# A change to a kernel

A Trainium2 kernel in Tile for eight cores. Each change is traced through the code before it is run; then its result is given, and at the end why.

## The reference

~~~python
import numpy as np
import jax
import jax.numpy as jnp
def _softmax(x, axis=-1):
    return jax.nn.softmax(x, axis=axis)
def _gelu(x):
    return jax.nn.gelu(x, approximate=True)
def _silu(x):
    return jax.nn.silu(x)
def _sigmoid(x):
    return jax.nn.sigmoid(x)
def _layernorm(x, axis=-1, eps=1e-05):
    m = jnp.mean(x, axis=axis, keepdims=True)
    v = jnp.var(x, axis=axis, keepdims=True)
    return (x - m) / jnp.sqrt(v + eps)
def _scatter_add(tgt, idx, src, axis=0):
    return tgt.at[idx].add(src)
def _segment_sum(src, seg, n):
    return jax.ops.segment_sum(src, seg, n)
kernel_name = 'mk_seq_postln_d1_jaxref_r8_5776bb'
def setup_float32(seed: int=0):
    np.random.seed(seed)
    _w = jnp.asarray
    def _L0_attn_setup():
        import jax, jax.numpy as jnp
        import numpy as np
        EMBED_DIM = 128
        VALUE_DIM = 256
        NUM_HEADS = 8
        KEY_DIM = EMBED_DIM // NUM_HEADS
        HEAD_DIM = VALUE_DIM // NUM_HEADS
        EPS = 1e-05
        B, S = (2, 256)
        def _xavier(k, shape, gain):
            a = gain * np.sqrt(6.0 / (shape[0] + shape[1]))
            return jax.random.uniform(k, shape, jnp.float32, -a, a)
        def _rel_pos(slen):
            lin = jnp.linspace(0.0, 1.0, KEY_DIM // 2)
            angle = jnp.repeat(1.0 / 10000.0 ** lin, 2)
            decay = jnp.log1p(-2.0 ** (-5.0 - jnp.arange(NUM_HEADS, dtype=jnp.float32)))
            idx = jnp.arange(slen, dtype=jnp.float32)
            sin = jnp.sin(idx[:, None] * angle[None, :])
            cos = jnp.cos(idx[:, None] * angle[None, :])
            diff = idx[:, None] - idx[None, :]
            m = jnp.where(diff[None] >= 0, jnp.exp(diff[None] * decay[:, None, None]), 0.0)
            m = m / jnp.sqrt(m.sum(-1, keepdims=True))
            return (sin, cos, m)
        def _rotate_every_two(x):
            x1 = x[..., ::2]
            x2 = x[..., 1::2]
            return jnp.stack((-x2, x1), axis=-1).reshape(x.shape)
        key = jax.random.key(0)
        ks = jax.random.split(key, 6)
        g = 2.0 ** (-2.5)
        return {'x': jax.random.normal(ks[0], (B, S, EMBED_DIM), jnp.float32), 'wq': _xavier(ks[1], (EMBED_DIM, EMBED_DIM), g), 'wk': _xavier(ks[2], (EMBED_DIM, EMBED_DIM), g), 'wv': _xavier(ks[3], (EMBED_DIM, VALUE_DIM), g), 'wg': _xavier(ks[4], (EMBED_DIM, VALUE_DIM), g), 'wo': _xavier(ks[5], (VALUE_DIM, EMBED_DIM), 1.0)}
    _L0_attn_in = _L0_attn_setup()
    def _L0_ffn_setup():
        import jax, jax.numpy as jnp
        import numpy as np
        E = 8
        H = 128
        F = 128
        K = 2
        B, T = (2, 128)
        key = jax.random.key(0)
        k1, k2, k3, k4 = jax.random.split(key, 4)
        return {'hidden_states': jax.random.normal(k1, (B, T, H), dtype=jnp.float32), 'router_weight': jax.random.normal(k2, (E, H), dtype=jnp.float32), 'gate_up_proj': jax.random.normal(k3, (E, 2 * F, H), dtype=jnp.float32), 'down_proj': jax.random.normal(k4, (E, H, F), dtype=jnp.float32)}
    _L0_ffn_in = _L0_ffn_setup()
    _d = {'L0_attn_x': _L0_attn_in['x'], 'L0_attn_wq': _L0_attn_in['wq'], 'L0_attn_wk': _L0_attn_in['wk'], 'L0_attn_wv': _L0_attn_in['wv'], 'L0_attn_wg': _L0_attn_in['wg'], 'L0_attn_wo': _L0_attn_in['wo'], 'L0_ffn_router_weight': _L0_ffn_in['router_weight'], 'L0_ffn_gate_up_proj': _L0_ffn_in['gate_up_proj'], 'L0_ffn_down_proj': _L0_ffn_in['down_proj']}
    _x0 = _d['L0_attn_x']
    _d['L0_attn_x'] = jax.random.normal(jax.random.fold_in(jax.random.key(0), 1), (8, 1024, 128), dtype=_x0.dtype)
    del _x0
    return _d
def reference_float32(L0_attn_x, L0_attn_wq, L0_attn_wk, L0_attn_wv, L0_attn_wg, L0_attn_wo, L0_ffn_router_weight, L0_ffn_gate_up_proj, L0_ffn_down_proj):
    def _L0_attn_ref(x, wq, wk, wv, wg, wo):
        import jax, jax.numpy as jnp
        import numpy as np
        EMBED_DIM = 128
        VALUE_DIM = 256
        NUM_HEADS = 8
        KEY_DIM = EMBED_DIM // NUM_HEADS
        HEAD_DIM = VALUE_DIM // NUM_HEADS
        EPS = 1e-05
        B, S = (2, 256)
        def _xavier(k, shape, gain):
            a = gain * np.sqrt(6.0 / (shape[0] + shape[1]))
            return jax.random.uniform(k, shape, jnp.float32, -a, a)
        def _rel_pos(slen):
            lin = jnp.linspace(0.0, 1.0, KEY_DIM // 2)
            angle = jnp.repeat(1.0 / 10000.0 ** lin, 2)
            decay = jnp.log1p(-2.0 ** (-5.0 - jnp.arange(NUM_HEADS, dtype=jnp.float32)))
            idx = jnp.arange(slen, dtype=jnp.float32)
            sin = jnp.sin(idx[:, None] * angle[None, :])
            cos = jnp.cos(idx[:, None] * angle[None, :])
            diff = idx[:, None] - idx[None, :]
            m = jnp.where(diff[None] >= 0, jnp.exp(diff[None] * decay[:, None, None]), 0.0)
            m = m / jnp.sqrt(m.sum(-1, keepdims=True))
            return (sin, cos, m)
        def _rotate_every_two(x):
            x1 = x[..., ::2]
            x2 = x[..., 1::2]
            return jnp.stack((-x2, x1), axis=-1).reshape(x.shape)
        b, s, _ = x.shape
        sin, cos, mask = _rel_pos(s)
        q = x @ wq
        k = x @ wk * KEY_DIM ** (-0.5)
        v = x @ wv
        g = x @ wg
        q = q.reshape(b, s, NUM_HEADS, KEY_DIM).transpose(0, 2, 1, 3)
        k = k.reshape(b, s, NUM_HEADS, KEY_DIM).transpose(0, 2, 1, 3)
        qr = q * cos + _rotate_every_two(q) * sin
        kr = k * cos + _rotate_every_two(k) * sin
        vr = v.reshape(b, s, NUM_HEADS, HEAD_DIM).transpose(0, 2, 1, 3)
        qk = jnp.einsum('bhik,bhjk->bhij', qr, kr) * mask[None]
        denom = jnp.clip(jnp.abs(jax.lax.stop_gradient(qk).sum(-1, keepdims=True)), 1.0, None)
        qk = qk / denom
        out = jnp.einsum('bhij,bhjd->bihd', qk, vr)
        out = out * jax.lax.rsqrt(jnp.mean(out * out, axis=-1, keepdims=True) + EPS)
        out = out.reshape(b, s, VALUE_DIM)
        out = jax.nn.silu(g) * out
        return out @ wo
    def _L0_ffn_ref(hidden_states, router_weight, gate_up_proj, down_proj):
        import jax, jax.numpy as jnp
        import numpy as np
        E = 8
        H = 128
        F = 128
        K = 2
        B, T = (2, 128)
        b, t, h_dim = hidden_states.shape
        h = hidden_states.reshape(-1, h_dim)
        logits = h @ router_weight.T
        probs = jax.nn.softmax(logits, axis=-1)
        top_v, top_i = jax.lax.top_k(probs, K)
        top_v = top_v / top_v.sum(axis=-1, keepdims=True)
        combine = (jax.nn.one_hot(top_i, E, dtype=top_v.dtype) * top_v[..., None]).sum(axis=1)
        combine = combine.T
        def body(acc, xs):
            gu, dp, w = xs
            gate, up = jnp.split(h @ gu.T, 2, axis=-1)
            out = jax.nn.silu(gate) * up @ dp.T
            return (acc + w[:, None] * out, None)
        acc0 = jnp.zeros_like(h)
        final, _ = jax.lax.scan(body, acc0, (gate_up_proj, down_proj, combine))
        return final.reshape(b, t, h_dim)
    x = L0_attn_x
    x = _layernorm(x + _L0_attn_ref(x, L0_attn_wq, L0_attn_wk, L0_attn_wv, L0_attn_wg, L0_attn_wo), axis=-1)
    x = _layernorm(x + _L0_ffn_ref(x, L0_ffn_router_weight, L0_ffn_gate_up_proj, L0_ffn_down_proj), axis=-1)
    return x
_drawn_inputs = setup_float32
def setup_float32(seed=0):
    import zlib
    import numpy as np
    out = dict(_drawn_inputs(seed))
    spreads = {}
    factors = {}
    for name, (base, spread) in spreads.items():
        noise = np.random.default_rng([zlib.crc32(name.encode()), seed]).standard_normal(out[name].shape)
        drawn = base * np.exp(spread * noise) if base else spread * noise
        out[name] = jnp.asarray(drawn.astype(out[name].dtype))
    for name, factor in factors.items():
        out[name] = (out[name] * factor).astype(out[name].dtype)
    return out
def setup_inputs():
    return {k: jnp.asarray(v).astype(jnp.bfloat16) for k, v in setup_float32(0).items()}
def reference(**inputs):
    out = reference_float32(**{k: v.astype(jnp.float32) for k, v in inputs.items()})
    return jax.tree.map(lambda v: v.astype(jnp.bfloat16), out)
~~~

## The kernel

This version passes the check below. Parts that the changes do not touch are left out, as marked.

~~~python
from collections import defaultdict
import ml_dtypes
import numpy as np
from concourse import bass, mybir
A = mybir.AluOpType
F = mybir.ActivationFunctionType
AX = mybir.AxisListType
bf = mybir.dt.bfloat16
f32 = mybir.dt.float32
i32 = mybir.dt.int32
u32 = mybir.dt.uint32
S, D, NH, KD, HD = 1024, 128, 8, 16, 32
NC_, G, GT = 8, 4, 256
EPS = 1e-5
def input_shard_spec():
    return {"L0_attn_x": (("core_a", "core_b", "hbm"), None, None)}
def _tables():
    lin = np.linspace(0.0, 1.0, KD // 2, dtype=np.float32)
    ang = np.repeat((1.0 / np.float32(10000.0) ** lin).astype(np.float32), 2).astype(np.float64)
    pos = np.arange(S, dtype=np.float64)
    ld = np.log1p(-(2.0 ** (-5.0 - np.arange(NH, dtype=np.float64))))
    cos, sin = np.cos(pos[:, None] * ang), np.sin(pos[:, None] * ang)
    sgn = np.where(np.arange(KD) % 2 == 0, -1.0, 1.0)
    norm = np.cumsum(np.exp(pos[:, None] * ld[None, :]), axis=0)
    qs = np.exp((pos[:, None] - S / 2) * ld) / np.sqrt(norm)
    ks = np.exp(-(pos[:, None] - S / 2) * ld) * KD**-0.5
    q = np.stack([cos[:, None, :] * qs[:, :, None], (sin * sgn)[:, None, :] * qs[:, :, None]], axis=2)
    q = q.reshape(S, 2, 128).transpose(2, 1, 0)
    k = np.stack([cos[:, None, :] * ks[:, :, None], (sin * sgn)[:, None, :] * ks[:, :, None]], axis=1)
    k = k.reshape(NC_, 128, 256).transpose(1, 0, 2)
    b = ml_dtypes.bfloat16
    return np.ascontiguousarray(q).astype(b), np.ascontiguousarray(k).astype(b)
def _consts():
    b = ml_dtypes.bfloat16
    eye = np.eye(128)
    tri = (np.arange(128)[:, None] <= np.arange(128)[None, :]).astype(np.float64)
    cen = eye - 1.0 / 128
    blk = (np.arange(128)[:, None] // 32 == np.arange(4)[None, :]).astype(np.float64)
    ones = np.ones((128, 1))
    return np.concatenate([eye, tri, cen, blk, blk / 32, ones], axis=1).astype(b)
def _sel():
    s = np.zeros((8, 10, 128))
    for h in range(8):
        s[h, h // 4, (h % 4) * 32 : (h % 4) * 32 + 32] = 1
        s[h, 2 + h] = 1
    return s.astype(ml_dtypes.bfloat16)
BA = [[68963.586, 25236.944, 7006.621, 24554.486], [37839.032, 16923.122, -1080.615, -44170.724], [36384.983, 22676.653, 19782.807, 19445.44]]
BM = [27863.216, 23139.639, 6842.299, 4783.428]
WINDOW = 0
HOT, MARGIN = 11849.736, 441.013
PREP, PREP2, PREP3 = 53920.212, 19581.169, 23484.552
ENG = {'K2_0': 'A', 'guT0': 'A', 'guT1': 'A', 'guT2': 'A', 'guT3': 'A', 'hT0': 'A', 'hT1': 'A', 'hT2': 'A', 'kr0': 'V', 'kr1': 'V', 'kr3': 'V', 'kr7': 'V', 'mine11': 'V', 'rT2': 'A', 'rT3': 'A', 'up01': 'A', 'up02': 'A', 'up10': 'A', 'up11': 'A', 'up13': 'A', 'up20': 'A', 'up30': 'A', 'up32': 'A', 'up33': 'A', 'wT1': 'A', 'wb00': 'V', 'wb01': 'V', 'wb02': 'V', 'wb20': 'V', 'wb32': 'V', 'wb33': 'V', 'xT0': 'A', 'xT1': 'A', 'xT2': 'A'}
WPE = ()
ROOT = (3,)
PARTS = [1, 1, 1, 2]
TICK, COLS, PHASE = 3413.0, 3060, 1813.0
DVE_MASK = [(2, 3), (2,), (0, 1, 2, 3), (0, 1, 2)]
POOL_W = [(0,), (3,), (3,), (0,)]
class Plan:
    CROSS = {"PE": 197, "V": 160, "A": 185, "P": 260, "D": 0}
    def __init__(self, banks):
        self.ops, self.banks = [], banks
    def op(self, eng, dur, reads, writes, fn, prio=0.0):
        pe = dur if eng == "PE" else None
        dur = pe[0] + 0.5 * pe[1] if pe else dur
        self.ops.append(dict(i=len(self.ops), e=eng, d=dur, pe=pe, r=list(reads), w=list(writes), fn=fn, p=prio, deps=set(), succ=set()))
    def solve(self):
        window = WINDOW
        ops = self.ops
        writers, readers = defaultdict(list), defaultdict(list)
        users = defaultdict(set)
        for o in ops:
            for b in o["r"]:
                o["deps"].update(writers[b])
                readers[b].append(o["i"])
            for b in o["w"]:
                o["deps"].update(readers[b])
                o["deps"].update(writers[b])
                if readers[b]:
                    writers[b], readers[b] = [], []
                writers[b].append(o["i"])
            for b in o["r"] + o["w"]:
                if b[0] == "#":
                    users[b].add(o["i"])
            o["deps"].discard(o["i"])
        for o in ops:
            for j in o["deps"]:
                ops[j]["succ"].add(o["i"])
        rank = [0.0] * len(ops)
        for o in reversed(ops):
            t = 0.0
            for j in o["succ"]:
                t = max(t, rank[j] + self.lat(o, ops[j]))
            rank[o["i"]] = t + o["d"]
        fin, free = {}, defaultdict(float)
        left = {b: set(u) for b, u in users.items()}
        held, slots = {}, [(0.0, ())] * self.banks
        ndeps = [len(o["deps"]) for o in ops]
        ready = {o["i"]: 0.0 for o in ops if not o["deps"]}
        order, ticks, last = [], defaultdict(float), {}
        while ready:
            best = {}
            for i, t in ready.items():
                o = ops[i]
                need = [b for b in o["w"] if b[0] == "#" and b not in held]
                if need:
                    if len(slots) < len(need):
                        continue
                    t = max(t, sorted(slots)[len(need) - 1][0])
                t = max(t, free[o["e"]])
                for b in o["r"] + o["w"]:
                    if b in last and last[b][0] != o["e"]:
                        t = max(t, last[b][1])
                best.setdefault(o["e"], []).append((t, i))
# ... lines 115 to 123 left out
            del ready[i]
            extra = [last[b][2] for b in o["r"] + o["w"] if b in last and last[b][0] != o["e"]]
            for b in o["w"]:
                if b[0] == "#" and b not in held:
                    held[b] = True
                    slot = min(slots)
                    slots.remove(slot)
# ... lines 131 to 133 left out
            if o["e"] == "PE":
                gap = t - free["PE"] - 60
                while free["PE"] > 0 and gap > 0:
                    n = 256 * self.cycle(ticks, t - gap)
                    if gap < n:
# ... lines 139 to 184 left out
    def cycle(self, ticks, t):
        k = int((t + PHASE) // TICK)
        if ticks[k - 1] < COLS:
            return 0.835
        return 0.42 if ticks[k - 2] < COLS else 0.52
    def lat(self, a, b):
        if a["e"] == b["e"]:
            return {"PE": 0.0, "V": 127.0, "A": 130.0, "P": 60.0}.get(a["e"], 0.0)
        return self.CROSS.get(a["e"], 0)
def ps(n):
    return 1.042 * n + 68
def fast(n):
    return 0.52 * n + 68
def act(n):
    return 0.833 * n + 52
def pool(n):
    return 2.02 * n + 106
def mm(*n):
    return (sum(28.0 for k in n if k < 64), sum(k for k in n if k >= 64), sum(n))
def kernel(tc, ins, outs):
    nc = tc.nc
    V, SC, P, T = nc.vector, nc.scalar, nc.gpsimd, nc.tensor
# ... lines 207 to 212 left out
    iota_d = nc.inline_tensor(np.tile(np.arange(8, dtype=np.float32), (128, 1)), name="iota_c")
    with (
        tc.sbuf_pool(name="one", bufs=1) as one,
        tc.tile_pool(name="dr", bufs=1, space=bass.MemoryType.DRAM) as dr,
        tc.psum_pool(name="pst", bufs=1) as pst,
        tc.psum_pool(name="ps", bufs=6) as ps_pool,
    ):
        xs = one.tile([128, NC_, 128], bf, name="xs")
        cst = one.tile([128, 393], bf, name="cst")
        sel = one.tile([8, 10, 128], bf, name="sel")
        W = one.tile([128, 512], bf, name="W")
        wg = one.tile([128, 2, 128], bf, name="wg")
        wq = one.tile([128, 128], bf, name="wq")
        qtab = one.tile([128, 2, S], bf, name="qtab")
        ktab = one.tile([128, NC_, 256], bf, name="ktab")
        gu = one.tile([128, 16, 128], bf, name="gu")
        dn = one.tile([128, 8, 128], bf, name="dn")
        wo = one.tile([128, 2, 128], bf, name="wo")
        rw = one.tile([8, 128], bf, name="rw")
        iota = one.tile([128, 8], f32, name="iota")
# ... lines 233 to 257 left out
        identt = one.tile([128, 128], bf, name="identt")
# ... lines 259 to 262 left out
        zero = one.tile([128, 512], bf, name="zero")
        V.memset(zero[:], 0.0)
        v = one.tile([128, NC_, NH, 33], bf, name="v")
        V.memset(v[:, :, :, 32:33], 1.0)
        mhalf = one.tile([128, 2], f32, name="mhalf")
        V.memset(mhalf[:], -0.5)
        warm = one.tile([128, 1], f32, name="warm")
        epst = one.tile([128, 1], f32, name="epst")
        V.memset(epst[:], EPS)
        SC.activation(warm[:], zero[:, 0:1], F.Silu)
        def sb(shape, dt, name):
            return one.tile(shape, dt, name=name)
# ... lines 275 to 281 left out
        dnTc = sb([128, 8, 128], bf, "dnTc")
        Q2 = sb([128, 2, S], bf, "Q2")
        K2 = sb([128, 2, S], bf, "K2")
        kr = sb([128, NC_, NH, 2, KD], bf, "kr")
        kprod = sb([128, NC_, 2, 128], bf, "kprod")
        sgT = sb([128, 2, S], bf, "sgT")
        sm = [[sb([128, 2, 2, 128], bf, f"sm{g}_{r}") for r in range(4)] for g in range(G)]
        stb = [sb([128, 2, 33], bf, f"stb{i}") for i in range(NC_)]
        kb = [sb([128, 2, 4], bf, f"kb{i}") for i in range(NC_)]
        hT = sb([128, S], bf, "hT")
        wdr = [dr.tile([8, GT], bf, name=f"wdr{g}") for g in range(G)]
# ... lines 293 to 295 left out
        st = pst.tile([128, 512], f32, name="st_bank")[:, 0:66].rearrange("p (t d) -> p t d", t=2)
        plan = Plan(6)
        tiles = {}
        def bank(name, shape, dt):
            if name not in tiles:
                tiles[name] = ps_pool.tile(shape, dt, name="p_" + name[1:], tag="b")
            return tiles[name]
        def move(eng, n, dst, src):
            return (fast(n), lambda: V.tensor_copy(dst(), src())) if eng == "V" else (act(n), lambda: SC.copy(dst(), src()))
        def mop(key, n, reads, writes, dst, src, pr):
            eng = ENG.get(key, "V")
            d, fn = move(eng, n, dst, src)
            plan.op(eng, d, reads, writes, fn, pr)
# ... lines 309 to 315 left out
        wp = pst.tile([128, 512], f32, name="wp")
        def fill(n):
            for _ in range(n):
                T.matmul(wp[:, 0:256], lhsT=zero[:, 0:128], rhs=zero[:, 0:256], start=True, stop=True)
        def warmup():
            fill(4)
# ... lines 322 to 332 left out
        def make_xT(g, pr):
            def tr():
                p_ = bank(f"#xT{g}", [128, 2, 128], bf)
                for c in range(2):
                    T.transpose(p_[:, c], xs[:, 2 * g + c], ident)
            op("PE", mm(128, 128), [f"xs{g}", "ident"], [f"#xT{g}"], tr, pr)
            mop(
                f"xT{g}", 256, [f"#xT{g}"], [f"xT{g}"],
                lambda: xT[:, g * GT : g * GT + GT].rearrange("p (c t) -> p c t", c=2), lambda: tiles[f"#xT{g}"][:], pr,
            )
        def prep_router():
            def a1():
                T.transpose(bank("#rw", [128, 8], bf)[:], rw[:], ident[0:8, 0:8])
            op("V", 105, ["cst"], ["cx0"], lambda: V.tensor_copy(cx[:, 0:128], cen), PREP2)
            op("PE", mm(8), ["rw", "ident"], ["#rw"], a1, PREP2)
            op("V", 75, ["#rw"], ["rwT"], lambda: V.tensor_copy(rwT[:], tiles["#rw"][:]), PREP2)
            op("PE", mm(8), ["rwT", "cst"], ["#rwc"], lambda: T.matmul(bank("#rwc", [128, 8], f32)[:], lhsT=cen, rhs=rwT[:], start=True, stop=True), PREP2)
            op("V", 77, ["#rwc"], ["cx1"], lambda: V.tensor_scalar(cx[:, 128:136], tiles["#rwc"][:], 0.5, None, A.mult), PREP2)
            op("V", 77, ["#rwc", "cx1"], ["rw_lo"], lambda: V.scalar_tensor_tensor(cx[:, 136:144], tiles["#rwc"][:], 0.5, cx[:, 128:136], A.mult, A.subtract), PREP2)
            def a2():
                for k in range(2):
                    T.transpose(bank("#woT", [128, 2, 128], bf)[:, k], wo[:, k], ident)
            op("PE", mm(128, 128), ["wo", "ident"], ["#woT"], a2, PREP2)
            op("V", fast(256), ["#woT"], ["woT"], lambda: V.tensor_copy(woT[:], tiles["#woT"][:]), PREP2)
            def a3():
                pr = bank("#wr", [128, 2, 136], f32)
                for k in range(2):
                    T.matmul(pr[:, k], lhsT=woT[:, k], rhs=cx[:, 0:136], start=True, stop=False)
                    T.matmul(pr[:, k, 128:136], lhsT=woT[:, k], rhs=cx[:, 136:144], start=False, stop=True)
            op("PE", mm(136, 136, 8, 8), ["woT", "cx0", "cx1", "rw_lo"], ["#wr"], a3, PREP2)
            op("V", ps(272), ["#wr"], ["wo_c"], lambda: V.tensor_copy(wo_c[:, :, 0:136], tiles["#wr"][:]), PREP2)
# ... lines 364 to 366 left out
        def prep_experts():
            for b in range(4):
                def tr(b=b):
                    p_ = bank(f"#ew{b}", [128, 4, 128], bf)
                    for i in range(4):
                        T.transpose(p_[:, i], gu[:, b * 4 + i], ident)
# ... lines 373 to 377 left out
            for b in range(2):
                def tr(b=b):
                    p_ = bank(f"#ed{b}", [128, 4, 128], f32)
                    for i in range(4):
                        T.matmul(p_[:, i], lhsT=dn[:, b * 4 + i], rhs=cen, start=True, stop=True)
                op("PE", mm(128, 128, 128, 128), ["dn", "cst"], [f"#ed{b}"], tr, PREP3)
                op("A", act(512), [f"#ed{b}"], [f"dnT{b}"], lambda b=b: SC.activation(dnTc[:, b * 4 : b * 4 + 4], tiles[f"#ed{b}"][:], F.Copy, scale=0.5), PREP3)
        def project(g, pr):
            gs = slice(g * GT, g * GT + GT)
            xt, half = f"xT{g}", g // 2
            for nm, w0, need in (("k", 0, ["wk", "wk2"]), ("v", 256, ["wv"])):
                def kv(nm=nm, w0=w0):
                    p1 = bank(f"#{nm}{g}", [128, 2, 256], f32)
                    for cc in range(2):
                        c = 2 * g + cc
                        T.matmul(p1[:, cc], lhsT=xT[:, c * 128 : c * 128 + 128], rhs=W[:, w0 : w0 + 256], start=True, stop=True)
                op("PE", mm(256, 256), [xt] + need, [f"#{nm}{g}"], kv, pr)
            op(
# ... lines 396 to 407 left out
            for cc in range(2):
                c = 2 * g + cc
                def dup(c=c):
                    a0, a1 = (
                        kprod[:, c, s].rearrange("p (h d) -> p h d", h=NH).unsqueeze(2).to_broadcast([128, NH, 2, KD]) for s in range(2)
                    )
                    (V if ENG.get(f"kr{c}") == "V" else P).tensor_tensor(kr[:, c], a0, a1, A.add)
                eng = ENG.get(f"kr{c}", "P")
                op(eng, pool(256) if eng == "P" else fast(256), [f"kprod{g}"], [f"kr{c}"], dup, pr)
            def qm():
                p_ = bank(f"#q{g}", [128, 2, GT], f32)
                for t in range(2):
                    T.matmul(p_[:, t], lhsT=Wq2[:, t].rearrange("p h s d -> p (h s d)"), rhs=xT[:, gs], start=True, stop=True)
            op("PE", mm(512), [xt, "Wq2"], [f"#q{g}"], qm, pr)
            op(
                "V", ps(512), [f"#q{g}", f"qtab{half}"], [f"Q2_{g}"],
                lambda: V.tensor_tensor(Q2[:, :, gs], tiles[f"#q{g}"][:], qtab[:, :, gs], A.mult), pr,
            )
            def gm():
                p_ = bank(f"#g{g}", [128, 2, GT], f32)
                for t in range(2):
                    T.matmul(p_[:, t], lhsT=wg[:, t], rhs=xT[:, gs], start=True, stop=True)
            op("PE", mm(512), [xt, "wg"], [f"#g{g}"], gm, pr)
            op("A", act(512), [f"#g{g}"], [f"sgT{g}"], lambda: SC.activation(sgT[:, :, gs], tiles[f"#g{g}"][:], F.Silu), pr)
            def kt():
                pk = bank(f"#kT{g}", [128, 2, 2, 128], bf)
                for cc in range(2):
                    for t in range(2):
                        T.transpose(pk[:, t, cc], kr[:, 2 * g + cc, 4 * t : 4 * t + 4].rearrange("p h s d -> p (h s d)"), ident)
# ... lines 437 to 441 left out
        def scores(g, pr):
            for r2 in range(2):
                def sc(r2=r2):
                    tl = [bank(f"#s{g}{r}", [128, 2, 2, 128], f32) for r in (2 * r2, 2 * r2 + 1)]
                    for cc in range(2):
                        sl = slice((2 * g + cc) * 128, (2 * g + cc) * 128 + 128)
                        for t in range(2):
                            for r, s_ in zip((2 * r2, 2 * r2 + 1), tl):
                                rows = slice(32 * r, 32 * r + 32)
                                T.matmul(
                                    s_[:, cc, t], lhsT=K2[rows, t, sl], rhs=Q2[rows, t, sl], start=True, stop=True, tile_position=(32 * r, 0)
                                )
                op(
                    "PE", (40.0, 540, 256), [f"K2_{g}", f"Q2_{g}"], [f"#s{g}{2 * r2}", f"#s{g}{2 * r2 + 1}"], sc, pr
                )
            for r in range(4):
                def views(r=r):
                    return (a[:].rearrange("p c t i -> p (c t) i") for a in (sm[g][r], tiles[f"#s{g}{r}"]))
                if r in DVE_MASK[g]:
                    def mask(views=views):
                        mv, sv = views()
                        V.tensor_tensor(mv, sv, tri.unsqueeze(1).to_broadcast([128, 4, 128]), A.mult)
                    op("V", ps(512), [f"#s{g}{r}", "cst"], [f"sm{g}{r}"], mask, pr)
                else:
                    def evac(views=views):
                        mv, sv = views()
                        SC.copy(mv, sv)
                    def tria(views=views):
                        mv, _ = views()
                        P.affine_select(
                            mv, mv, pattern=[[0, 4], [1, 128]], compare_op=A.is_ge, fill=0.0, base=0, channel_multiplier=-1
                        )
                    op("A", act(512), [f"#s{g}{r}"], [f"su{g}{r}"], evac, pr)
                    op("P", 579, [f"su{g}{r}"], [f"sm{g}{r}"], tria, pr)
            cs = [(cc, 2 * g + cc, slice((2 * g + cc) * 128, (2 * g + cc) * 128 + 128), slice(cc * 128, cc * 128 + 128)) for cc in range(2)]
            for cc, c, sl, ol in cs:
                if c == NC_ - 1:
                    continue
                def stm(c=c):
                    if c == 0:
                        T.matmul(st.rearrange("p t d -> p (t d)"), lhsT=ident, rhs=zero[:, 0:66], start=True, stop=True)
                    for t in range(2):
                        for r in range(4):
                            T.matmul(
                                st[32 * r : 32 * r + 32, t],
                                lhsT=kr[:, c, 4 * t + r].rearrange("p s d -> p (s d)"),
                                rhs=v[:, c, 4 * t + r],
                                start=False,
                                stop=True,
                                skip_group_check=True,
                                tile_position=(0, 32 * r),
                            )
                op("PE", (165.0, 0, 60), [f"kr{c}", f"v{c}", "ident"], ["st"], stm, pr)
                op("V", 133, ["st"], [f"stb{c + 1}"], lambda c=c: V.tensor_copy(stb[c + 1][:], st), pr)
                op(
                    "V", 77, ["st", "cst"], [f"kb{c + 1}"],
                    lambda c=c: V.tensor_tensor(
                        kb[c + 1][:],
                        st[:, :, 32:33].to_broadcast([128, 2, 4]),
                        blk4.unsqueeze(1).to_broadcast([128, 2, 4]),
                        A.mult,
                    ), pr,
                )
            sms = [f"sm{g}{r}" for r in range(4)]
            vs = [f"v{2 * g}", f"v{2 * g + 1}"]
            stbs = [f"stb{c}" for c in (2 * g, 2 * g + 1) if c]
            kbs = [f"kb{c}" for c in (2 * g, 2 * g + 1) if c]
            def avm():
                av = bank(f"#av{g}", [128, 2, GT], f32)
                for cc, c, sl, ol in cs:
                    for t in range(2):
                        for r in range(4):
                            rows = slice(32 * r, 32 * r + 32)
                            if c > 0:
                                T.matmul(
                                    av[rows, t, ol],
                                    lhsT=stb[c][rows, t, 0:32],
                                    rhs=Q2[rows, t, sl],
                                    start=True,
                                    stop=False,
                                    tile_position=(32 * r, 32 * r),
                                    skip_group_check=True,
                                )
                        for r in range(4):
                            T.matmul(
                                av[32 * r : 32 * r + 32, t, ol],
                                lhsT=v[:, c, 4 * t + r, 0:32],
                                rhs=sm[g][r][:, cc, t],
                                start=(c == 0),
                                stop=True,
                                tile_position=(0, 32 * r),
                                skip_group_check=True,
                            )
            op("PE", (420.0, 1024, 640), sms + vs + stbs + [f"Q2_{g}"], [f"#av{g}"], avm, pr)
            def rsm():
                stat = bank(f"#stat{g}", [128, 2, 2, NH], f32)
                T.matmul(stat[:].rearrange("p c k h -> p (c k h)"), lhsT=ident, rhs=zero[:, 0:32], start=True, stop=False)
                for cc, c, sl, ol in cs:
                    for t in range(2):
                        if c > 0:
                            T.matmul(stat[:, cc, 0, 4 * t : 4 * t + 4], lhsT=Q2[:, t, sl], rhs=kb[c][:, t], start=False, stop=False)
                        for r in range(4):
                            h = 4 * t + r
                            T.matmul(stat[:, cc, 0, h : h + 1], lhsT=sm[g][r][:, cc, t], rhs=ones, start=False, stop=False)
            op("PE", (680.0, 0, 60), sms + kbs + [f"Q2_{g}", "cst"], [f"#stat{g}"], rsm, pr)
            gs = slice(g * GT, g * GT + GT)
            sq, g1 = sb([128, 2, GT], bf, f"sq{g}"), sb([128, 2, GT], bf, f"g1{g}")
            op("A", act(512), [f"#av{g}"], [f"sq{g}"], lambda: SC.activation(sq[:], tiles[f"#av{g}"][:], F.Square), pr)
            op(
                "V", ps(512), [f"#av{g}", f"sgT{g}"], [f"g1{g}"],
                lambda: V.tensor_tensor(g1[:], tiles[f"#av{g}"][:], sgT[:, :, gs], A.mult), pr,
            )
            def ssm():
                stat = tiles[f"#stat{g}"]
                for cc in range(2):
                    for t in range(2):
                        T.matmul(
                            stat[:, cc, 1, 4 * t : 4 * t + 4],
                            lhsT=sq[:, t, cc * 128 : cc * 128 + 128],
                            rhs=blkm,
                            start=False,
                            stop=(cc == 1 and t == 1),
                        )
            op("PE", (90.0, 0, 16), [f"sq{g}", "cst"], [f"#stat{g}"], ssm, pr)
            return g1
        def attend(g, g1, pr):
            a, tt = sb([128, 2, NH], f32, f"den{g}"), sb([128, 2, NH], f32, f"tt{g}")
            y, u, rr = sb([128, 2, NH], f32, f"rs_y{g}"), sb([128, 2, NH], f32, f"rs_a{g}"), sb([128, 2, NH], bf, f"rs_r{g}")
            k = f"rs{g}"
            op("A", 66, [f"#stat{g}"], [f"den{g}"], lambda: SC.activation(a[:], tiles[f"#stat{g}"][:, :, 0], F.Square, scale=EPS**0.5), pr)
            op(
                "V", 85, [f"#stat{g}", f"den{g}"], [k],
                lambda: V.scalar_tensor_tensor(tt[:], a[:], EPS, tiles[f"#stat{g}"][:, :, 1], A.max, A.add), pr,
            )
            op("V", 77, [k], [k], lambda: V.tensor_scalar(y[:].bitcast(i32), tt[:].bitcast(i32), -0.5, float(0x5F3759DF), A.mult, A.add), pr)
            for it in range(2):
                op("V", 85, [k], [k], lambda: V.scalar_tensor_tensor(u[:], y[:], -0.5, tt[:], A.mult, A.mult), pr)
                op("V", 85, [k], [k], lambda: V.tensor_tensor(u[:], u[:], y[:], A.mult), pr)
                op(
                    "V", 85, [k], [k],
                    lambda it=it: V.scalar_tensor_tensor(rr[:] if it else y[:], u[:], 1.5, y[:], A.add, A.mult), pr,
                )
            def trr():
                p_ = bank(f"#rT{g}", [8, 2, 128], bf)
                for cc in range(2):
                    T.transpose(p_[:, cc], rr[:, cc], ident)
            rT = sb([8, 2, 128], bf, f"rT{g}")
            op("PE", mm(128, 128), [k, "ident"], [f"#rT{g}"], trr, pr)
            mop(f"rT{g}", 256, [f"#rT{g}"], [f"rT{g}"], lambda: rT[:], lambda: tiles[f"#rT{g}"][:], pr)
            def rbm():
                p_ = bank(f"#rb{g}", [128, 2, GT], f32)
                for t in range(2):
                    T.matmul(p_[:, t], lhsT=sel[:, t], rhs=rT[:].rearrange("e c t -> e (c t)"), start=True, stop=True)
            op("PE", (0.0, 512, 32), [f"rT{g}", "sel"], [f"#rb{g}"], rbm, pr)
            gT = sb([128, 2, GT], bf, f"gT{g}")
            op("V", ps(512), [f"#rb{g}", f"g1{g}"], [f"gT{g}"], lambda: V.tensor_tensor(gT[:], g1[:], tiles[f"#rb{g}"][:], A.mult), pr)
            def zm():
                pz = bank(f"#z{g}", [128, 2, 144], f32)
                for cc in range(2):
                    c = 2 * g + cc
                    lx = xT[:, c * 128 : c * 128 + 128]
                    z = pz[:, cc]
                    T.matmul(z, lhsT=lx, rhs=cx[:], start=True, stop=False)
                    for k in range(2):
                        lg = gT[:, k, cc * 128 : cc * 128 + 128]
                        T.matmul(z, lhsT=lg, rhs=wo_c[:, k], start=False, stop=(k == 1))
            op("PE", mm(*[144] * 6), [f"gT{g}", f"xT{g}", "cx0", "cx1", "rw_lo", "wo_c", "wr_lo"], [f"#z{g}"], zm, pr)
            ssz, junk = sb([128, 2], f32, f"ssz{g}"), sb([128, 2, 128], bf, f"junk{g}")
# ... lines 610 to 621 left out
            def trh():
                p_ = bank(f"#hT{g}", [128, 2, 128], bf)
                for cc in range(2):
                    T.transpose(p_[:, cc], h[:, cc], ident)
# ... lines 626 to 662 left out
            def trw():
                p_ = bank(f"#wT{g}", [8, 2, 128], bf)
                for cc in range(2):
                    T.transpose(p_[:, cc], wc[:, cc], ident)
            op("PE", mm(128, 128), [f"wc{g}", "ident"], [f"#wT{g}"], trw, pr)
            mop(f"wT{g}", 256, [f"#wT{g}"], [f"wT{g}"], lambda: wT[:], lambda: tiles[f"#wT{g}"][:], pr)
            if g in WPE:
                for e2 in range(4):
                    def wbm(e2=e2):
                        p_ = bank(f"#wb{g}{e2}", [128, 2, GT], f32)
                        for j in range(2):
                            T.matmul(p_[:, j], lhsT=sel[:, 2 + 2 * e2 + j], rhs=wT[:].rearrange("e c t -> e (c t)"), start=True, stop=True)
                    op("PE", (0.0, 512, 32), [f"wT{g}", "sel"], [f"#wb{g}{e2}"], wbm, pr)
                    if ENG.get(f"wb{g}{e2}", "A") == "A":
# ... lines 677 to 693 left out
        def ln_rstd(name, key, ss, pr):
            r = sb([128, 2], f32, "ln_r" + name)
            t = sb([128, 2], f32, "ln_t" + name)
            op("P", 152, key, ["lt" + name], lambda: P.tensor_scalar(t[:], ss[:], EPS, None, A.add), pr)
            op("P", 664, ["lt" + name, "mhalf"], ["rstd" + name], lambda: P.tensor_tensor(r[:], t[:], mhalf[:], A.pow), pr)
            return r
        def moe(g, pr):
            hs = hT[:, g * GT : g * GT + GT]
            ac, sl_, t_, us = (sb([128, 8, GT], bf, f"{n}{g}") for n in ("act", "silu", "tmul", "ups"))
            for e2 in range(4):
                es = slice(2 * e2, 2 * e2 + 2)
                for u, nm in ((0, "ga"), (1, "up")):
                    def gum(e2=e2, u=u, nm=nm):
                        p_ = bank(f"#{nm}{g}{e2}", [128, 2, GT], f32)
                        for j in range(2):
                            T.matmul(p_[:, j], lhsT=guT[:, 4 * e2 + 2 * j + u], rhs=hs, start=True, stop=True)
                    op("PE", mm(512), [f"hT{g}", f"guT{e2}"], [f"#{nm}{g}{e2}"], gum, pr)
                op("A", act(512), [f"#ga{g}{e2}"], [f"si{g}{e2}"], lambda e2=e2, es=es: SC.activation(sl_[:, es], tiles[f"#ga{g}{e2}"][:], F.Silu), pr)
                if ENG.get(f"up{g}{e2}") == "A":
                    op("A", act(512), [f"#up{g}{e2}"], [f"us{g}{e2}"], lambda e2=e2, es=es: SC.copy(us[:, es], tiles[f"#up{g}{e2}"][:]), pr)
                    op(
                        "V", fast(512), [f"si{g}{e2}", f"us{g}{e2}"], [f"tm{g}{e2}"],
                        lambda es=es: V.tensor_tensor(t_[:, es], sl_[:, es], us[:, es], A.mult), pr,
                    )
                else:
                    op(
                        "V", ps(512), [f"si{g}{e2}", f"#up{g}{e2}"], [f"tm{g}{e2}"],
                        lambda e2=e2, es=es: V.tensor_tensor(t_[:, es], sl_[:, es], tiles[f"#up{g}{e2}"][:], A.mult), pr,
                    )
                if g in WPE and ENG.get(f"wb{g}{e2}", "A") == "V":
                    op(
                        "V", ps(512), [f"tm{g}{e2}", f"#wb{g}{e2}"], [f"ac{g}{e2}"],
                        lambda e2=e2, es=es: V.tensor_tensor(ac[:, es], t_[:, es], tiles[f"#wb{g}{e2}"][:], A.mult), pr,
                    )
                    continue
                on_pool = e2 in POOL_W[g]
                op(
                    "P" if on_pool else "V", pool(512) if on_pool else fast(512), [f"tm{g}{e2}", f"wbc{g}{e2}"], [f"ac{g}{e2}"],
                    lambda es=es, on_pool=on_pool: (P if on_pool else V).tensor_tensor(ac[:, es], t_[:, es], wbc[g][:, es], A.mult), pr,
                )
            keys = [f"#y{g}{k}" for k in range(2)]
            def y0():
                for k in range(2):
                    T.matmul(bank(keys[k], [128, 128], f32)[:], lhsT=hs[:, k::2], rhs=cen, start=True, stop=False)
            def ye(e2, last):
                for e in (2 * e2, 2 * e2 + 1):
                    for k in range(2):
                        T.matmul(tiles[keys[k]][:], lhsT=ac[:, e, k::2], rhs=dnTc[:, e], start=False, stop=(last and e % 2 == 1))
            seq = [e for e in range(4) if e not in POOL_W[g]] + list(POOL_W[g])
            for n, e2 in enumerate(seq):
                op(
                    "PE", mm(*([128] * (6 if n == 0 else 4))),
                    [f"ac{g}{e2}", f"dnT{e2 // 2}", f"hT{g}", "cst"] + (keys if n else []), keys,
                    lambda e2=e2, n=n: ((y0() if n == 0 else None), ye(e2, n == 3)), pr,
                )
            ssy, junk = sb([128, 2], f32, f"ssy{g}"), sb([128, 2, 128], bf, f"junky{g}")
            if g in ROOT:
                sis = [f"si{q}{e2}" for q in range(G) for e2 in range(4)]
                op("A", 1350, sis, ["sqrt"], lambda: SC.activation(warm[:], epst[:], F.Sqrt), pr)
            for k in range(2):
                if ENG.get(f"sqy{g}{k}", "A") == "V":
                    op(
                        "V", ps(128), [keys[k]], [f"ssy{g}{k}"],
                        lambda k=k: V.tensor_tensor_reduce(junk[:, k], tiles[keys[k]][:], tiles[keys[k]][:], 1.0 / D, 0.0, A.mult, A.add, ssy[:, k : k + 1]), pr,
                    )
                else:
                    op(
                        "A", 251, [keys[k]], [f"ssy{g}{k}"],
                        lambda k=k: SC.activation(junk[:, k], tiles[keys[k]][:], F.Square, scale=D**-0.5, accum_out=ssy[:, k : k + 1]), pr,
                    )
            if g in ROOT:
                sd, r = sb([128, 2], f32, f"sd{g}"), sb([128, 2], f32, f"ln_r2_{g}")
                op("A", 190, [f"ssy{g}0", f"ssy{g}1", "sqrt"], [f"sd{g}"], lambda: SC.activation(sd[:], ssy[:], F.Sqrt, bias=epst[:]), pr)
                op("V", 71, [f"sd{g}"], [f"rstd2_{g}"], lambda: V.reciprocal(r[:], sd[:]), pr)
            else:
                r = ln_rstd(f"2_{g}", [f"ssy{g}0", f"ssy{g}1"], ssy, pr)
            for k in range(2):
                if ENG.get(f"mine{g}{k}", "VA"[k]) == "V":
                    op("V", 258, [keys[k], f"rstd2_{g}"], [f"mine{g}{k}"], lambda k=k: V.tensor_scalar(mine[g][:, k], tiles[keys[k]][:], r[:, k : k + 1], None, A.mult), pr)
                else:
                    op("A", 251, [keys[k], f"rstd2_{g}"], [f"mine{g}{k}"], lambda k=k: SC.activation(mine[g][:, k], tiles[keys[k]][:], F.Copy, scale=r[:, k : k + 1]), pr)
        ov = out.rearrange("r (g p k) d -> g p r (k d)", g=G, p=128, k=2)
        with tc.collective(replica_groups=[list(range(8))], shared_outs=[r[:] for r in recv], sems=sum(PARTS)) as cc:
            def send(g, j):
                n = 128 // PARTS[g]
                rows = slice(j * n, j * n + n)
                cc.remote_dma_broadcast_einops(
                    recv[g][rows], mine[g][rows].rearrange("p k d -> p (k d)"), remote_sem=cc.sems[sum(PARTS[:g]) + j], repeat="R p f -> S p R f"
                )
            def store(g, j):
                n = 128 // PARTS[g]
                rows = slice(j * n, j * n + n)
                cc.wait_inc(cc.sems[sum(PARTS[:g]) + j], 16, acquire=[recv[g][rows]])
                nc.sync.dma_start(out=ov[g, rows], in_=recv[g][rows])
            prep_router()
            prep_experts()
            for g in range(G):
                make_xT(g, BA[0][g] + PREP)
                project(g, BA[0][g])
                g1 = scores(g, BA[1][g])
                attend(g, g1, BA[2][g])
                pr = BM[g]
                moe(g, pr)
                for j in range(PARTS[g]):
                    k, n = f"{g}_{j}", PARTS[g]
                    op("P", 40, [f"mine{g}0", f"mine{g}1"], ["s1" + k], lambda g=g, j=j: send(g, j), pr)
                    op("Zs" + k, 300, ["s1" + k], ["s2" + k], None, pr)
                    op("D", 1456 / n, ["s2" + k], ["s3" + k], None, pr)
                    op("Zt" + k, 320, ["s3" + k], ["s4" + k], None, pr)
                    op("SP", 379, ["s4" + k], ["s5" + k], lambda g=g, j=j: store(g, j), pr)
                    op("Zu" + k, 650, ["s5" + k], ["s6" + k], None, pr)
                    op("D", 1570 / n, ["s6" + k], ["s7" + k], None, pr)
                    op("Zv" + k, 1000, ["s7" + k], ["s8" + k], None, pr)
            order = plan.solve()
            ET = mybir.EngineType
            with tc.manual_schedule(engines={ET.PE, ET.Activation, ET.DVE, ET.Pool, ET.SP}):
                for o in order:
                    fill(o["fill"])
                    if o["fn"] is not None:
                        o["fn"]()
~~~

## The check

Each version is built for the chip and then run in the instruction-level simulator with its race detector on. The run must end, and the outputs must be finite and agree with the reference within bounds. A version can fail by a data race, a semaphore race, a deadlock, NaN or inf, wrong values, a read of memory that it has not written, or a refusal by the build. The simulator fills memory that was never written with NaN and refuses most reads of bytes that still belong to an earlier tile. Tile gives a tile its slot at its first write; tiles of one tag take their slots in the order in which the code first writes them, while other ready work may be reordered; a deadlock over slots is found when the kernel is built.

## Change 1, to the kernel above

~~~diff
--- before.py
+++ after.py
@@ -51,8 +51,7 @@
 PREP, PREP2, PREP3 = 53920.212, 19581.169, 23484.552
 ENG = {'K2_0': 'A', 'guT0': 'A', 'guT1': 'A', 'guT2': 'A', 'guT3': 'A', 'hT0': 'A', 'hT1': 'A', 'hT2': 'A', 'kr0': 'V', 'kr1': 'V', 'kr3': 'V', 'kr7': 'V', 'mine11': 'V', 'rT2': 'A', 'rT3': 'A', 'up01': 'A', 'up02': 'A', 'up10': 'A', 'up11': 'A', 'up13': 'A', 'up20': 'A', 'up30': 'A', 'up32': 'A', 'up33': 'A', 'wT1': 'A', 'wb00': 'V', 'wb01': 'V', 'wb02': 'V', 'wb20': 'V', 'wb32': 'V', 'wb33': 'V', 'xT0': 'A', 'xT1': 'A', 'xT2': 'A'}
 WPE = ()
-ROOT = (3,)
-PARTS = [1, 1, 1, 2]
+LAST = 3
 TICK, COLS, PHASE = 3413.0, 3060, 1813.0
 DVE_MASK = [(2, 3), (2,), (0, 1, 2, 3), (0, 1, 2)]
 POOL_W = [(0,), (3,), (3,), (0,)]
@@ -508,31 +507,32 @@
             kbs = [f"kb{c}" for c in (2 * g, 2 * g + 1) if c]
             def avm():
                 av = bank(f"#av{g}", [128, 2, GT], f32)
-                for cc, c, sl, ol in cs:
+                for cc, c, sl, ol in cs[g == 0 :]:
                     for t in range(2):
                         for r in range(4):
                             rows = slice(32 * r, 32 * r + 32)
-                            if c > 0:
-                                T.matmul(
-                                    av[rows, t, ol],
-                                    lhsT=stb[c][rows, t, 0:32],
-                                    rhs=Q2[rows, t, sl],
-                                    start=True,
-                                    stop=False,
-                                    tile_position=(32 * r, 32 * r),
-                                    skip_group_check=True,
-                                )
+                            T.matmul(
+                                av[rows, t, ol],
+                                lhsT=stb[c][rows, t, 0:32],
+                                rhs=Q2[rows, t, sl],
+                                start=(cc == (g == 0) and t == 0),
+                                stop=False,
+                                tile_position=(32 * r, 32 * r),
+                                skip_group_check=True,
+                            )
+                for cc, c, sl, ol in cs:
+                    for t in range(2):
                         for r in range(4):
                             T.matmul(
                                 av[32 * r : 32 * r + 32, t, ol],
                                 lhsT=v[:, c, 4 * t + r, 0:32],
                                 rhs=sm[g][r][:, cc, t],
-                                start=(c == 0),
+                                start=False,
                                 stop=True,
                                 tile_position=(0, 32 * r),
                                 skip_group_check=True,
                             )
-            op("PE", (420.0, 1024, 640), sms + vs + stbs + [f"Q2_{g}"], [f"#av{g}"], avm, pr)
+            op("PE", (218.0, 1024 if g else 768, 640), sms + vs + stbs + [f"Q2_{g}"], [f"#av{g}"], avm, pr)
             def rsm():
                 stat = bank(f"#stat{g}", [128, 2, 2, NH], f32)
                 T.matmul(stat[:].rearrange("p c k h -> p (c k h)"), lhsT=ident, rhs=zero[:, 0:32], start=True, stop=False)
@@ -747,7 +747,7 @@
                     lambda e2=e2, n=n: ((y0() if n == 0 else None), ye(e2, n == 3)), pr,
                 )
             ssy, junk = sb([128, 2], f32, f"ssy{g}"), sb([128, 2, 128], bf, f"junky{g}")
-            if g in ROOT:
+            if g == LAST:
                 sis = [f"si{q}{e2}" for q in range(G) for e2 in range(4)]
                 op("A", 1350, sis, ["sqrt"], lambda: SC.activation(warm[:], epst[:], F.Sqrt), pr)
             for k in range(2):
@@ -761,7 +761,7 @@
                         "A", 251, [keys[k]], [f"ssy{g}{k}"],
                         lambda k=k: SC.activation(junk[:, k], tiles[keys[k]][:], F.Square, scale=D**-0.5, accum_out=ssy[:, k : k + 1]), pr,
                     )
-            if g in ROOT:
+            if g == LAST:
                 sd, r = sb([128, 2], f32, f"sd{g}"), sb([128, 2], f32, f"ln_r2_{g}")
                 op("A", 190, [f"ssy{g}0", f"ssy{g}1", "sqrt"], [f"sd{g}"], lambda: SC.activation(sd[:], ssy[:], F.Sqrt, bias=epst[:]), pr)
                 op("V", 71, [f"sd{g}"], [f"rstd2_{g}"], lambda: V.reciprocal(r[:], sd[:]), pr)
@@ -773,6 +773,7 @@
                 else:
                     op("A", 251, [keys[k], f"rstd2_{g}"], [f"mine{g}{k}"], lambda k=k: SC.activation(mine[g][:, k], tiles[keys[k]][:], F.Copy, scale=r[:, k : k + 1]), pr)
         ov = out.rearrange("r (g p k) d -> g p r (k d)", g=G, p=128, k=2)
+        PARTS = [2 if g == LAST else 1 for g in range(G)]
         with tc.collective(replica_groups=[list(range(8))], shared_outs=[r[:] for r in recv], sems=sum(PARTS)) as cc:
             def send(g, j):
                 n = 128 // PARTS[g]
~~~

### Trace

1. Hunks in the diff's order.
 - Constants: `ROOT = (3,)` and `PARTS = [1, 1, 1, 2]` leave; `LAST = 3` comes.
 - `avm`: the state matmuls (`lhsT=stb[c]`) move into a loop of their own over `cs[g == 0 :]`, and the `if c > 0` guard goes. Their `start` becomes `cc == (g == 0) and t == 0`. The intra matmuls (`lhsT=v`) follow in a second loop with `start=False`. The bank is `#av{g}`, tag `b`.
 - The plan cost of `avm` changes to `(218.0, 1024 if g else 768, 640)`.
 - Two tests `if g in ROOT` become `if g == LAST`.
 - `PARTS` is rebuilt inside `kernel` just before `tc.collective`; it touches the semaphore count and the row splits.

2. Names and Python rules. `PARTS = [2 if g == LAST else 1 for g in range(G)]` gives [1, 1, 1, 2], sum 5, as the removed constant did. `send(3, 1)` has n = 64, rows 64 to 128, semaphore 3 + 1 = 4, the last of five. The assignment makes `PARTS` a local of `kernel`, so any earlier use there would fail; the printed uses are the `sems=sum(PARTS)` line, `send`, `store` and the final loop, all later. The left-out lines of `kernel` cannot be checked for this. `g == LAST` holds only for 3, the one member of the old tuple. A bool slice bound is legal, since a bool is an integer index.

3. Which bank is at stake? `av` is `[128, 2, GT]` f32: 2 × 256 × 4 = 2048 bytes per partition, exactly one bank. Column block (t, cc) is columns 256t + 128cc up to 128 more. Row block r is quadrant r. The Trainium skill's PSUM page says a `first_mm` matmul clears the written-bits over the whole 2 KiB bank on the quadrants that it writes, and that a matmul without it overwrites where the bit is clear and adds where it is set.

4. Run g = 1, so `cs[0:]`, chunks 2 and 3.
 - cc = 0, t = 0, r = 0: `start` is (0 == False and True) = True. Quadrant 0's bits are cleared for the bank, then columns 0–127 are written and set. r = 1, 2, 3 do the same for their own quadrants.
 - cc = 0, t = 1: start False, columns 256–383. Bits are clear, so the product overwrites.
 - cc = 1, t = 0: 1 == False is False, so start False; columns 128–255 have clear bits and are overwritten. cc = 1, t = 1 likewise on 384–511.
 - Every block now holds its state term with bits set. The intra loop, cc = 0 to 1, t = 0 to 1, r = 0 to 3, adds once to each block.
 No start occurs after any partial sum exists in the same quadrant. g = 2 and g = 3 run identically with chunks 4, 5 and 6, 7.

5. Run g = 0. `cs[True:]` is the entry cc = 1, c = 1 alone, so `stb[0]` is never read, which matters because its producer, writing `stb[c + 1]`, starts at 1. At t = 0, `start` is (1 == True and True) = True, so each quadrant is cleared and columns 128–255 are written; t = 1 overwrites 384–511. The intra loop then takes cc = 0: columns 0–127 and 256–383 have clear bits and are overwritten with the causal term alone, right for the first chunk. cc = 1 adds to its state term.

6. Could a stale bank from an earlier tile leak in? The six slots of tag `b` rotate, so bits left set by the previous tile are expected. For every quadrant the first write in the bank is a start: r = 0 to 3 of the first (cc, t) trip all carry it. A set bit in a block not yet written would add old data; step 4's clear covers all 512 columns, so none survives. The simulator follows these bits.

7. Do the matmuls collide among themselves? State matmuls sit at tile `(32 * r, 32 * r)`: K is 32 rows, output quadrant r. Within one quadrant all of them use the same row tile r. Neighbours r and r + 1 use different row tiles but different quadrants; the skill reports the measured collisions of row tiles for one bank × quadrant, and clean runs across quadrants for engine pairs, while AWS's tiling guide words the row-tile rule per bank. That wording would apply equally to the old r = 0 to 3 run; new is only that the run lasts 16 matmuls instead of 4. Intra matmuls use `(0, 32 * r)` with K = 128, covering every row group, and the switch from state to intra now happens once rather than once per (cc, t) that has state matmuls. Matmuls start and complete in program order by the TensorE page, so clear, overwrite and add land as written.

8. Do the operands exist when `avm` is emitted? The op reads `sms + vs + stbs + [f"Q2_{g}"]`; `stbs` lists the nonzero chunks, `stb1` for g = 0 and both others later. All state reads now come first, and those keys gate the whole op. No wait was removed; `sq` and `g1` still read `#av{g}` after it.

9. Can the new cost reorder the schedule badly? The three-element form is the same. `solve` orders by key dependencies, built before durations matter, and holds banks by `#` users; the choosing and freeing lines are left out. Printed keys on the st path: `stm` writes `st`, `stb`/`kb` copies read it, and the next `stm` waits on those readers. For `#stat`, `ssm` is ordered after `rsm` as a second writer, and `den` reads both. A different order remains a topological one among these.

10. Group checks and numerics. Both matmuls carry `skip_group_check=True`, so interleaved open groups are not refused by that check. The sum per block is the same two terms in f32.

11. Weighing. The riskiest access is g = 0's intra write to cc = 0 with `start=False`, closed by the cc = 1, t = 0 start that clears the entire bank in each quadrant. A smaller risk lies in unseen uses of the removed names and in the new schedule. The forecast is that the version passes.

Verdict before the run: it passes the check (chance of passing: 86 in 100).

### Result

The version passed the check.

## Why change 1 passed

A near version gave wrong values:

~~~text
AssertionError: relative error 1.372812e-01 > 2e-2
assert 0.13728124676298636 < 0.02
~~~

From that version to this one:

~~~diff
--- before.py
+++ after.py
@@ -516,5 +516,5 @@
                                 lhsT=stb[c][rows, t, 0:32],
                                 rhs=Q2[rows, t, sl],
-                                start=True,
+                                start=(cc == (g == 0) and t == 0),
                                 stop=False,
                                 tile_position=(32 * r, 32 * r),
@@ -528,5 +528,5 @@
                                 lhsT=v[:, c, 4 * t + r, 0:32],
                                 rhs=sm[g][r][:, cc, t],
-                                start=(c == 0),
+                                start=False,
                                 stop=True,
                                 tile_position=(0, 32 * r),
~~~

The weak place is the zero region. `av` fills one bank: 2 × 256 fp32 is 2048 bytes. The Trainium skill's PSUM page gives the deciding rule: a start clears the written-bits of that whole bank on the quadrants written, and a later matmul without start overwrites where the bit is clear.

With all state matmuls issued first, `start=(cc == (g == 0) and t == 0)` fires once per quadrant, before any partial sum exists. The other state blocks overwrite, and the intra matmuls with `start=False` add, or overwrite chunk 0, which has no state term.

The near version kept `start=True` on every state matmul. For g = 1 to 3, each later (cc, t) start cleared the earlier blocks' bits, so only the last block kept its state term; the intra matmul overwrote the other three. For g = 0, `start=(c == 0)` also cleared what remained, so both state blocks were lost: 11 of 14 in all. That is finite and wrong, which fits `relative error 1.372812e-01 > 2e-2`; only these two `start` lines differ.

The same flags were sound in the earlier kernel because each (cc, t) block's intra matmuls followed its state matmuls before the next start.

The trace in hindsight. The forecast was right. Steps 4 and 5 decided it: they ran the starts block by block and found none after a partial sum in the same quadrant, which is exactly what the near version breaks.

Step 7 is false in one count: "the run lasts 16 matmuls instead of 4" holds for g = 1 to 3; for g = 0 the state loop has one cc, two t and four r, so 8.

Step 7's doubt about row tiles sharing a bank is settled for the simulator only; a chip run is not run. The result also settles step 2's worry over unseen uses of `PARTS` and step 9's over the new schedule, both of which rested partly on left-out lines.

To carry over. To carry over, as a check: when several accumulation groups in one PSUM bank and quadrant are regrouped so that they are open together, check that no matmul after the first issued there per quadrant carries start, and that each later first write meets clear bits or zeros.
